# A change to a kernel

A Trainium2 kernel in Tile. Each change is traced through the code before it is run; then its result is given, and at the end why.

## The inputs

The reference program's inputs, by name, type and shape:

~~~text
x: float32 [16, 128, 256]
ctx_512: float32 [16, 128, 128]
itok_BxS2xS_0_7: int32 [16, 128, 128]
L0_attn_W_Q: float32 [16, 256, 64]
L0_attn_b_Q: float32 [16, 64]
L0_attn_W_K: float32 [16, 256, 64]
L0_attn_b_K: float32 [16, 64]
L0_attn_W_V: float32 [16, 256, 64]
L0_attn_b_V: float32 [16, 64]
L0_attn_W_O: float32 [16, 64, 256]
L0_attn_b_O: float32 [256]
L0_xattn_proj_in: float32 [8, 512, 256]
L0_xattn_proj_out: float32 [8, 256, 512]
L0_ffn_router_w: float32 [256, 16]
L0_ffn_wg_r: float32 [16, 256, 64]
L0_ffn_wu_r: float32 [16, 256, 64]
L0_ffn_wd_r: float32 [16, 64, 256]
L0_ffn_wg_s: float32 [2, 256, 128]
L0_ffn_wu_s: float32 [2, 256, 128]
L0_ffn_wd_s: float32 [2, 128, 256]
L1_attn_Wqkv: float32 [256, 768]
L1_attn_Wproj: float32 [256, 256]
L1_attn_bproj: float32 [256]
L1_xattn_Wq: float32 [256, 256]
L1_xattn_bq: float32 [256]
L1_xattn_Wk: float32 [128, 256]
L1_xattn_bk: float32 [256]
L1_xattn_Wv: float32 [128, 256]
L1_xattn_bv: float32 [256]
L1_xattn_Wo: float32 [256, 256]
L1_xattn_bo: float32 [256]
L1_ffn_gate_w: float32 [8, 256]
L1_ffn_gate_b: float32 [8]
L1_ffn_rms_w: float32 [8]
L1_ffn_w1: float32 [8, 256, 512]
L1_ffn_b1: float32 [8, 512]
L1_ffn_w2: float32 [8, 512, 256]
L1_ffn_b2: float32 [8, 256]
~~~

## The kernel

This version passes the check below. Parts that the changes do not touch are left out, as marked.

~~~python
from contextlib import ExitStack
import concourse.bass as bass
import concourse.tile as tile
from concourse import mybir
from concourse.masks import make_identity
from concourse._compat import with_exitstack
F32 = mybir.dt.float32
I32 = mybir.dt.int32
AF = mybir.ActivationFunctionType
ALU = mybir.AluOpType
AX = mybir.AxisListType
P = 128
D = 256
KC = D // P
NB = 16
GB = 4
# ... lines 17 to 38 stand in the diff
            out=x, in_=a["x"][g * GB:(g + 1) * GB].rearrange("b p d -> p b d")
        )
        return x
    def load_w(pool, name, *parts):
        w = pool.tile([P, 2048], F32, tag=pool.name, name=name)
        views, at = [], 0
        for part in parts:
            p_, r, c = part.shape
            v = w[:, at:at + r * c].rearrange("p (r c) -> p r c", r=r)
# ... lines 48 to 69 stand in the diff
    nc.gpsimd.memset(ones, 1.0)
    mhalf = cp.tile([P, GB], F32, tag="mhalf", name="mhalf")
    nc.gpsimd.memset(mhalf, -0.5)
    def keep_where(t, pattern, base, mult, fill):
        nc.gpsimd.affine_select(
            out=t, in_=t, pattern=pattern, compare_op=ALU.is_ge,
            fill=fill, base=base, channel_multiplier=mult,
        )
    def mask(name, fill, width):
        t = cp.tile([P, P], F32, tag=name, name=name)
        nc.gpsimd.memset(t, 3.0e38)
        if width is None:
            keep_where(t, [[-1, P]], 0, 1, fill)
        else:
            keep_where(t, [[-1, P]], width, 1, fill)
            keep_where(t, [[1, P]], width, -1, fill)
# ... lines 86 to 95 stand in the diff
    nc.gpsimd.memset(hm, 1.0)
    keep_where(hm, [[-16, 8]], 0, 1, 0.0)
    keep_where(hm, [[16, 8]], 15, -1, 0.0)
    nc.vector.tensor_tensor(hm4, hm[:, 0:4], hm[:, 4:8], ALU.add)
    nc.vector.tensor_reduce(even, hm.rearrange("p (r k) -> p k r", k=2), AX.X, ALU.add)
    order = cp.tile([P, GB, 16], F32, tag="order", name="order")
    nc.gpsimd.iota(
# ... lines 103 to 122 stand in the diff
    bp1 = spread("L1_attn_bproj")
    bq1 = const("bq1", [P, KC], a["L1_xattn_bq"])
    bk1 = const("bk1", [P, KC], a["L1_xattn_bk"])
    bv1 = spread("L1_xattn_bv")
    bo1 = spread("L1_xattn_bo")
    gw = const("gw", [P, KC, 8], a["L1_ffn_gate_w"])
    gb = spread("L1_ffn_gate_b")
# ... lines 130 to 148 stand in the diff
                nc.scalar.copy(xT[:, c, :], pt)
        return xT
    class Norm:
        def __init__(self, x):
            self.x = x
            self.mv = sp.tile([P, GB, 2], F32, tag="mv", name="mv")
        def bias(self, row):
# ... lines 156 to 162 stand in the diff
            else:
# ... lines 164 to 172 stand in the diff
            rstd = sp.tile([P, GB], F32, tag="rstd", name="rstd")
            nc.gpsimd.tensor_tensor(rstd, ve, mhalf, ALU.pow)
            for b in range(GB):
                nc.vector.tensor_scalar(
                    self.x[:, b, :], self.x[:, b, :],
                    self.mv[:, b, 0:1], rstd[:, b:b + 1], ALU.subtract, ALU.mult,
# ... lines 179 to 395 stand in the diff
        for c in range(KC):
            pq = bank("H")
            project(pq, w, slice(c * P, (c + 1) * P), xT)
            if bias is None:
                nc.vector.tensor_scalar(qT[:, c, :], pq, 0.25, None, ALU.mult)
            else:
                nc.vector.tensor_scalar(
                    qT[:, c, :], pq, bias[:, c:c + 1], 0.25, ALU.add, ALU.mult
                )
# ... lines 405 to 476 stand in the diff
        it = p2.tile([P, GB, P], I32, tag="it", name="it", bufs=1)
        nc.sync.dma_start(
            out=it, in_=a["itok_BxS2xS_0_7"][g * GB:(g + 1) * GB].rearrange("b k s -> k b s")
        )
# ... lines 481 to 503 stand in the diff
                nc.sync.dma_start(
                    out=held[4 * q + r:4 * q + r + 1, :], in_=sums[32 * r:32 * r + 1, :]
                )
            yield 1.0
        gates_of[g] = held
    def ensemble0(x, xT, g):
        gates = {}
        w_exp0 = {}
        def hidden(i):
            e, c = divmod(i, 4)
            if c == 0:
                w_exp0[e] = load_expert0(e)
                gates[e] = p2.tile([P, T], F32, tag="sg", name="gt")
                nc.sync.dma_start(
                    out=gates[e], in_=gates_of[g][e:e + 1, :].to_broadcast([P, T])
                )
            ph = bank("H")
            project(ph, w_exp0[e][0], slice(c * P, (c + 1) * P), xT)
            hT = p3.tile([P, T], F32, tag="hT", name="hT")
            nc.vector.scalar_tensor_tensor(
# ... lines 524 to 530 stand in the diff
        norm.done()
    def small(tag, n=16):
        return p2.tile([P, GB, n], F32, tag=tag, name=tag)
    def narrow(tag):
        return p2.tile([P, GB], F32, tag=tag, name=tag)
    def wide(t, n):
        return t.unsqueeze(2).to_broadcast([P, GB, n])
    def route(xT):
# ... lines 539 to 545 stand in the diff
        nm = narrow("r_nm")
        nc.vector.tensor_reduce(nm, pl, AX.X, ALU.max, negate=True)
        pr = small("r_p")
        nc.vector.tensor_tensor(pr, pl, wide(nm, 16), ALU.add)
        nc.scalar.activation(pr, pr, AF.Exp)
        tot = narrow("r_t")
        nc.vector.tensor_reduce(tot, pr, AX.X, ALU.add)
        nc.vector.reciprocal(tot, tot)
        nc.vector.tensor_tensor(pr, pr, wide(tot, 16), ALU.mult)
        def best(p, k):
            m = narrow(f"r_m{k}")
            nc.vector.tensor_reduce(m, p, AX.X, ALU.max)
            at = small(f"r_at{k}")
            nc.vector.tensor_tensor(at, p, wide(m, 16), ALU.is_equal)
            nc.vector.tensor_tensor(at, at, order, ALU.mult)
            first = narrow(f"r_f{k}")
            nc.vector.tensor_reduce(first, at, AX.X, ALU.min)
            one = small(f"r_o{k}")
            nc.vector.tensor_tensor(one, at, wide(first, 16), ALU.is_equal)
            return m, one
        m1, o1 = best(pr, 1)
        rest = small("r_rest")
        nc.vector.scalar_tensor_tensor(
            out=rest, in0=o1, scalar=-2.0, in1=pr, op0=ALU.mult, op1=ALU.add
        )
        m2, o2 = best(rest, 2)
        den = narrow("r_den")
        nc.vector.tensor_tensor(den, m1, m2, ALU.add)
        nc.vector.tensor_scalar(den, den, 1e-9, None, ALU.add)
        nc.vector.reciprocal(den, den)
        for m, o in ((m1, o1), (m2, o2)):
            nc.vector.tensor_tensor(m, m, den, ALU.mult)
# ... lines 578 to 587 stand in the diff
        nc.sync.dma_start(out=held, in_=comb)
# ... lines 589 to 613 stand in the diff
                    )
# ... lines 615 to 623 stand in the diff
        norm.done()
    def gate1(xT):
# ... lines 626 to 632 stand in the diff
        yield 0.9
        lo = small("g_l", 8)
        nc.vector.tensor_tensor(lo, pl, gb.unsqueeze(1).to_broadcast([P, GB, 8]), ALU.add)
        sq = small("g_s", 8)
        nc.vector.tensor_tensor(sq, lo, lo, ALU.mult)
        ms = narrow("g_ms")
        nc.vector.tensor_reduce(ms, sq, AX.X, ALU.add)
        nc.vector.tensor_scalar(ms, ms, 0.125, EPS_RMS, ALU.mult, ALU.add)
        rs = narrow("g_rs")
        nc.gpsimd.tensor_tensor(rs, ms, mhalf, ALU.pow)
        nc.vector.tensor_tensor(lo, lo, wide(rs, 8), ALU.mult)
        nc.vector.tensor_tensor(
            lo, lo, rms.unsqueeze(1).to_broadcast([P, GB, 8]), ALU.mult
        )
        nm = narrow("g_nm")
        nc.vector.tensor_reduce(nm, lo, AX.X, ALU.max, negate=True)
        nc.vector.tensor_tensor(lo, lo, wide(nm, 8), ALU.add)
        nc.scalar.activation(lo, lo, AF.Exp, scale=2.0)
        g = p2.tile([P, GB], F32, tag="g_g", name="g_g", bufs=4)
        nc.vector.tensor_reduce(g, lo, AX.X, ALU.add)
        nc.vector.reciprocal(g, g)
        den = narrow("g_d")
        nc.vector.tensor_scalar(den, g, 1e-6, None, ALU.add)
        nc.vector.reciprocal(den, den)
        nc.vector.tensor_tensor(g, g, den, ALU.mult)
        return g
    def experts1(x, xT, ng):
        w_exp1 = {}
        def hidden(i):
            e, c = divmod(i, 4)
            if c == 0:
                w_exp1[e] = load_expert1(e)
            ph = bank("H")
            project(ph, w_exp1[e][0], slice(c * P, (c + 1) * P), xT)
            hT = p3.tile([P, T], F32, tag="hT", name="hT")
            nc.scalar.activation(hT, ph, AF.Gelu, bias=b1[:, i:i + 1])
            return hT
        norm = Norm(x)
        for b in range(GB):
            nc.vector.scalar_tensor_tensor(
# ... lines 673 to 704 stand in the diff
        elif number == 3:
            yield from attention1(x, xT)
        elif number == 4:
            yield from cross1(x, xT, g)
        else:
            yield from experts1(x, xT, extra[g])
            nc.sync.dma_start(
# ... lines 712 to 761 stand in the diff
    def chunks(w):
        *lead, k, n = w.shape
        w = w.reshape(*lead, k // P, P, n)
        return np.swapaxes(w, -3, -2)
    def heads(w):
        return np.transpose(w, (1, 0, 2)).reshape(w.shape[1], -1)
    o = {k: v[k] for k in ("x", "ctx_512", "itok_BxS2xS_0_7")}
    for k in ("W_Q", "W_K", "W_V"):
        o[f"L0_attn_{k}"] = chunks(heads(v[f"L0_attn_{k}"]))
    o["L0_attn_W_O"] = chunks(v["L0_attn_W_O"].reshape(-1, D))
    for k in ("b_Q", "b_K"):
        o[f"L0_attn_{k}"] = v[f"L0_attn_{k}"].reshape(8, P).T
    o["L0_attn_b_V"] = v["L0_attn_b_V"].reshape(1, -1)
    o["L0_attn_b_O"] = v["L0_attn_b_O"].reshape(1, -1)
# ... lines 776 to 778 left out
    for k in ("wg_r", "wu_r", "wg_s", "wu_s"):
        o[f"L0_ffn_{k}"] = chunks(heads(v[f"L0_ffn_{k}"]))
    for k in ("wd_r", "wd_s"):
        o[f"L0_ffn_{k}"] = chunks(v[f"L0_ffn_{k}"].reshape(-1, D))
    o["L1_attn_Wqkv"] = chunks(v["L1_attn_Wqkv"])
    o["L1_attn_Wproj"] = chunks(v["L1_attn_Wproj"])
# ... lines 785 to 787 left out
    o["L1_xattn_Wo"] = chunks(v["L1_xattn_Wo"])
# ... lines 789 to 800 left out
def kernel(**inputs):
# ... lines 802 to 804 left out
    arrays, args = {}, {}
    for name, t in _layouts(inputs).items():
        arrays[f"in_{name}"] = t
        args[name] = nc.dram_tensor(
# ... lines 809 to 815 left out
~~~

## The check

Each version is built for the chip and then run in the instruction-level simulator with its race detector on. The run must end, and the outputs must be finite and agree with the reference within bounds. A version can fail by a data race, a semaphore race, a deadlock, NaN or inf, wrong values, a read of memory that it has not written, or a refusal by the build. The simulator fills memory that was never written with NaN and refuses most reads of bytes that still belong to an earlier tile. Tile gives a tile its slot at its first write; tiles of one tag take their slots in the order in which the code first writes them, while other ready work may be reordered; a deadlock over slots is found when the kernel is built.

## Change 1, to the kernel above

~~~diff
--- before.py
+++ after.py
@@ -17,22 +17,28 @@
 NG = NB // GB
 T = GB * P
 NH = 16
-LAG = 2
 EPS = 1e-5
 EPS_RMS = 2.0 ** -23
 @with_exitstack
 def kernel_body(ctx: ExitStack, tc: tile.TileContext, a: dict, out: bass.AP):
     nc = tc.nc
     cp = ctx.enter_context(tc.tile_pool(name="const", bufs=1))
-    wp = ctx.enter_context(tc.tile_pool(name="weights", bufs=3))
+    wp = ctx.enter_context(tc.tile_pool(name="dense", bufs=3))
+    ap = ctx.enter_context(tc.tile_pool(name="attn", bufs=2))
     xp = ctx.enter_context(tc.tile_pool(name="acts", bufs=NG))
     p2 = ctx.enter_context(tc.tile_pool(name="p2", bufs=2))
     p3 = ctx.enter_context(tc.tile_pool(name="p3", bufs=3))
-    dp = ctx.enter_context(tc.tile_pool(name="dram", bufs=2, space=bass.MemoryType.DRAM))
+    p4 = ctx.enter_context(tc.tile_pool(name="p4", bufs=4))
+    dp = ctx.enter_context(tc.tile_pool(name="dram", bufs=NG, space=bass.MemoryType.DRAM))
     sp = ctx.enter_context(tc.tile_pool(name="small", bufs=4))
     ps = ctx.enter_context(tc.tile_pool(name="psum", bufs=2, space=bass.MemoryType.PSUM))
     def bank(tag):
         return ps.tile([P, T], F32, tag=tag, name=f"ps{tag}")
+    def mm(*args, **kw):
+        return tc.keep_in_program_order(nc.tensor.matmul(*args, **kw))
+    def transpose(out_, in_):
+        n = in_.shape[0]
+        return tc.keep_in_program_order(nc.tensor.transpose(out_, in_, ident[:n, :n]))
     def load_x(g):
         x = xp.tile([P, GB, D], F32, tag="x", name="x")
         nc.sync.dma_start(
@@ -48,22 +54,28 @@
             nc.sync.dma_start(out=v, in_=part)
             views.append(v)
             at += r * c
-        return views if len(views) > 1 else views[0]
-    first = ExitStack()
-    f1 = first.enter_context(tc.tile_pool(name="first1", bufs=4))
-    f3 = first.enter_context(tc.tile_pool(name="first3", bufs=1))
-    fz = first.enter_context(tc.tile_pool(name="firstz", bufs=4))
-    f2 = first.enter_context(tc.tile_pool(name="first2", bufs=2))
-    xs = [load_x(0)]
-    wq0 = load_w(f1, "wq0", a["L0_attn_W_Q"])
-    wk0 = load_w(f1, "wk0", a["L0_attn_W_K"])
-    wv0 = load_w(f1, "wv0", a["L0_attn_W_V"])
-    xs += [load_x(g) for g in range(1, NG)]
-    wo0 = load_w(f1, "wo0", a["L0_attn_W_O"])
+        return views
+    def load_quad(j):
+        cols = slice(j * D, (j + 1) * D)
+        return load_w(
+            ap, f"wquad{j}", a["L0_attn_W_Q"][:, :, cols], a["L0_attn_W_K"][:, :, cols],
+            a["L0_attn_W_V"][:, :, cols], a["L0_attn_W_O"][:, 2 * j:2 * j + 2, :],
+        )
     def load_expert0(e):
         return load_w(wp, f"we0_{e}", a["L0_xattn_proj_in"][e], a["L0_xattn_proj_out"][e])
     def load_expert1(e):
         return load_w(wp, f"we1_{e}", a["L1_ffn_w1"][e], a["L1_ffn_w2"][e])
+    def load_experts(t):
+        if t == 0:
+            return load_w(wp, "ws", a["L0_ffn_wg_s"], a["L0_ffn_wu_s"], a["L0_ffn_wd_s"])
+        cols = slice((t - 1) * D, t * D)
+        return load_w(
+            wp, f"wr{t}", a["L0_ffn_wg_r"][:, :, cols], a["L0_ffn_wu_r"][:, :, cols],
+            a["L0_ffn_wd_r"][:, 2 * t - 2:2 * t, :],
+        )
+    xs = [load_x(0)]
+    first_quad = load_quad(0)
+    xs += [load_x(g) for g in range(1, NG)]
     ident = cp.tile([P, P], F32, tag="ident", name="ident")
     make_identity(nc, ident)
     ones = cp.tile([P, P], F32, tag="ones", name="ones")
@@ -86,10 +98,6 @@
         return t
     causal = mask("causal", -100000.0, None)
     band = mask("band", -1000000000.0, 8)
-    half = cp.tile([P, 2], F32, tag="half", name="half")
-    nc.gpsimd.memset(half, 1.0)
-    keep_where(half, [[-64, 2]], 0, 1, 0.0)
-    keep_where(half, [[64, 2]], 63, -1, 0.0)
     hm = cp.tile([P, 8], F32, tag="hm", name="hm")
     hm4 = cp.tile([P, 4], F32, tag="hm4", name="hm4")
     even = cp.tile([P, 2], F32, tag="even", name="even")
@@ -103,20 +111,17 @@
         order, pattern=[[0, GB], [1, 16]], base=-16, channel_multiplier=0,
         allow_small_or_imprecise_dtypes=True,
     )
-    def const(name, shape, src, pool=None):
-        t = (pool or cp).tile(shape, F32, tag=name, name=name)
+    def const(name, shape, src):
+        t = cp.tile(shape, F32, tag=name, name=name)
         nc.gpsimd.dma_start(out=t, in_=src)
         return t
-    def spread(name, pool=None):
+    def spread(name):
         n = a[name].shape[1]
-        return const("b_" + name, [P, n], a[name].to_broadcast([P, n]), pool)
+        return const("b_" + name, [P, n], a[name].to_broadcast([P, n]))
     bq0 = const("bq0", [P, 8], a["L0_attn_b_Q"])
     bk0 = const("bk0", [P, 8], a["L0_attn_b_K"])
-    bk0h = cp.tile([P, 2, 8], F32, tag="bk0h", name="bk0h")
-    for h in range(2):
-        nc.vector.tensor_scalar(bk0h[:, h, :], bk0, half[:, h:h + 1], None, ALU.mult)
-    bv0 = spread("L0_attn_b_V", f3)
-    bo0 = spread("L0_attn_b_O", f3)
+    bv0 = spread("L0_attn_b_V")
+    bo0 = spread("L0_attn_b_O")
     ctxs = cp.tile([P, NB, P], F32, tag="ctx", name="ctx")
     nc.gpsimd.dma_start(out=ctxs, in_=a["ctx_512"].rearrange("b k s -> k b s"))
     rw = const("rw", [P, KC, 16], a["L0_ffn_router_w"])
@@ -130,19 +135,53 @@
     rms = spread("L1_ffn_rms_w")
     b1 = const("b1", [P, 32], a["L1_ffn_b1"])
     b2 = const("b2", [8, D], a["L1_ffn_b2"])
-    b2sum = cp.tile([P, D], F32, tag="b2sum", name="b2sum")
-    pb = bank("H")[:, :D]
-    nc.tensor.matmul(pb, lhsT=ones[0:8, :], rhs=b2, start=True, stop=True)
-    nc.vector.tensor_copy(b2sum, pb)
+    UNTIL = "until"
+    class Stream:
+        def __init__(self, gen):
+            self.gen, self.at, self.can, self.share, self.over = gen, 0.0, None, 0.0, False
+    class Weaver:
+        def __init__(self):
+            self.now = 0.0
+            self.short = []
+        def piece(self, t):
+            t.can = None
+            try:
+                got = next(t.gen)
+            except StopIteration:
+                t.over = True
+                return 0.0
+            if callable(got):
+                t.can = got
+            elif isinstance(got, tuple):
+                t.at = got[1]
+            else:
+                self.now += got
+                return got
+            return 0.0
+        def weave(self, main, side=None, us=(1.0, 1.0)):
+            main.share = 0.0
+            if side is not None:
+                side.share = 0.0
+            while not main.over:
+                mains = [t for t in (main, side) if t is not None and not t.over]
+                free = [t for t in self.short + mains if t.can is None or t.can()]
+                assert free, "nothing can go on"
+                ready = [t for t in free if t.at <= self.now]
+                if ready:
+                    t = min(ready, key=lambda t: (t in mains, t.share))
+                else:
+                    t = min(free, key=lambda t: t.at)
+                t.share += self.piece(t) / us[t is side]
+                if t.over and t in self.short:
+                    self.short.remove(t)
+    weaver = Weaver()
     def transposed(x, xT=None):
         if xT is None:
             xT = xp.tile([P, KC, T], F32, tag="xT", name="xT")
         for c in range(KC):
             pt = bank("H")
             for b in range(GB):
-                nc.tensor.transpose(
-                    pt[:, b * P:(b + 1) * P], x[:, b, c * P:(c + 1) * P], ident
-                )
+                transpose(pt[:, b * P:(b + 1) * P], x[:, b, c * P:(c + 1) * P])
             if c == 0:
                 nc.vector.tensor_copy(xT[:, c, :], pt)
             else:
@@ -156,7 +195,7 @@
             nc.gpsimd.tensor_tensor(
                 self.x, self.x, row.unsqueeze(1).to_broadcast([P, GB, D]), ALU.add
             )
-        def add(self, b, y, scale=None):
+        def add(self, b, y, scale=None, last=True):
             r = self.x[:, b, :]
             if scale is None:
                 nc.vector.tensor_tensor(r, y, r, ALU.add)
@@ -164,9 +203,10 @@
                 nc.vector.scalar_tensor_tensor(
                     out=r, in0=y, scalar=scale, in1=r, op0=ALU.mult, op1=ALU.add
                 )
-            st = sp.tile([P, 6], F32, tag="st", name="st")
-            nc.vector.bn_stats(st, r)
-            nc.vector.bn_aggr(self.mv[:, b, :], st)
+            if last:
+                st = sp.tile([P, 6], F32, tag="st", name="st")
+                nc.vector.bn_stats(st, r)
+                nc.vector.bn_aggr(self.mv[:, b, :], st)
         def done(self):
             ve = sp.tile([P, GB], F32, tag="ve", name="ve")
             nc.vector.tensor_scalar(ve, self.mv[:, :, 1], EPS, None, ALU.add)
@@ -179,217 +219,215 @@
                 )
     def project(pt, w, cols, xT):
         for c in range(KC):
-            nc.tensor.matmul(
-                pt, lhsT=w[:, c, cols], rhs=xT[:, c, :], start=c == 0, stop=c == KC - 1
-            )
-    def softmax(s, mask):
-        if mask is not None:
-            sm = p3.tile([P, 4, P], F32, tag="s", name="sm")
-            nc.vector.tensor_tensor(sm, s, mask.unsqueeze(1).to_broadcast([P, 4, P]), ALU.min)
-            s = sm
-        nmax = sp.tile([P, 4], F32, tag="nmax", name="nmax")
-        nc.vector.tensor_reduce(nmax, s, AX.X, ALU.max, negate=True)
-        e = p3.tile([P, 4, P], F32, tag="p", name="e", bufs=4)
-        total = sp.tile([P, 4], F32, tag="total", name="total")
-        for h in range(4):
+            mm(pt, lhsT=w[:, c, cols], rhs=xT[:, c, :], start=c == 0, stop=c == KC - 1)
+    def values(xT, w, k, evict):
+        v = p2.tile([P, GB, D], F32, tag="v", name="v")
+        for b in range(0, GB, 2):
+            pv = bank("H").rearrange("p (b f) -> p b f", b=2)
+            for i in range(2):
+                for c in range(k):
+                    mm(
+                        pv[:, i, :], lhsT=xT[:, c, (b + i) * P:(b + i + 1) * P],
+                        rhs=w[:, c, :], start=c == 0, stop=c == k - 1,
+                    )
+            evict(v[:, b:b + 2, :], pv)
+            yield 0.86 * k
+        return v
+    def softmax(s, seen):
+        n = 2 * s.shape[2]
+        if seen is not None:
+            sm = p2.tile([P, n, P], F32, tag="s", name="sm")
+            nc.vector.tensor_tensor(
+                sm.rearrange("p (s h) k -> p s h k", s=2), s,
+                seen.unsqueeze(1).unsqueeze(1).to_broadcast([P, 2, n // 2, P]), ALU.min,
+            )
+        nmax = sp.tile([P, n], F32, tag="nmax", name="nmax")
+        if seen is not None:
+            nc.vector.tensor_reduce(nmax, sm, AX.X, ALU.max, negate=True)
+        else:
+            nc.vector.tensor_reduce(
+                nmax.rearrange("p (s h) -> p s h", s=2), s, AX.X, ALU.max, negate=True
+            )
+        e = p3.tile([P, n, P], F32, tag="p", name="e")
+        total = sp.tile([P, n], F32, tag="total", name="total")
+        for h in range(n):
             nc.scalar.activation(
-                e[:, h, :], s[:, h, :], AF.Exp, bias=nmax[:, h:h + 1],
-                accum_out=total[:, h:h + 1],
-            )
-        inv = sp.tile([P, 4], F32, tag="inv", name="inv")
+                e[:, h, :], sm[:, h, :] if seen is not None else s[:, h // (n // 2), h % (n // 2), :],
+                AF.Exp, bias=nmax[:, h:h + 1], accum_out=total[:, h:h + 1],
+            )
+        inv = sp.tile([P, n], F32, tag="inv", name="inv")
         nc.vector.reciprocal(inv, total)
-        nc.gpsimd.tensor_tensor(e, e, inv.unsqueeze(2).to_broadcast([P, 4, P]), ALU.mult)
+        nc.gpsimd.tensor_tensor(e, e, inv.unsqueeze(2).to_broadcast([P, n, P]), ALU.mult)
         return e
     def weights_T(e):
         pt = bank("O").rearrange("p (h q) -> p h q", h=4)
         for h in range(4):
-            nc.tensor.transpose(pt[:, h, :], e[:, h, :], ident)
-        eT = p3.tile([P, 4, P], F32, tag="pt", name="eT", bufs=4)
+            transpose(pt[:, h, :], e[:, h, :])
+        eT = p4.tile([P, 4, P], F32, tag="pt", name="eT")
         nc.scalar.copy(eT, pt)
         return eT
-    def together(first, *steps):
-        for step in steps:
-            tc.add_manual_dep(
-                first.ins, step.ins.name,
-                mybir.DependencyInfo(mybir.DependencyClass.Sync, mybir.DependencyReason.DATA),
-                reason="together",
-            )
-    GAP = "gap"
-    class Stream:
-        def __init__(self, gen, us):
-            self.gen, self.us, self.done, self.at, self.can = gen, us, 0.0, 0.0, None
-    class Weaver:
-        def __init__(self):
-            self.now = 0.0
-            self.short = []
-        def piece(self, t):
-            t.can = None
-            try:
-                got = next(t.gen)
-            except StopIteration:
-                return False
-            if callable(got):
-                t.can = got
-            elif isinstance(got, tuple):
-                t.at = self.now + got[1]
-            else:
-                self.now += got
-                t.done += got
-            return True
-        def weave(self, *streams):
-            live = list(streams)
-            while live:
-                free = [t for t in self.short + live if t.can is None or t.can()]
-                assert free, "nothing can go on"
-                ready = [t for t in free if t.at <= self.now]
-                if ready:
-                    t = min(ready, key=lambda t: (t in live, t.done / t.us))
-                else:
-                    t = min(free, key=lambda t: t.at)
-                if not self.piece(t):
-                    (live if t in live else self.short).remove(t)
-    def pipelined(first, second, units, lag=LAG):
-        ahead = []
-        for u in units:
-            ahead.append((u, (yield from first(u))))
-            if len(ahead) > lag:
-                u0, got = ahead.pop(0)
-                yield from second(u0, got)
-        for u0, got in ahead:
-            yield from second(u0, got)
-    def attention0(x, xT, tag):
+    def attention0(x, xT, g):
         norm = Norm(x)
         norm.bias(bo0)
-        qkv = {}
-        zT = [None] * 4
+        heads = {}
         def project_quad(j):
+            wq, wk, wv, wo = first_quad if g == 0 and j == 0 else load_quad(j)
             qT = p2.tile([P, 2, T], F32, tag="qT", name="qT")
-            kT = f2.tile([P, 2, 2, T], F32, tag="kT", name="kT")
-            v = p2.tile([P, GB, D], F32, tag="v", name="v")
+            kT = p2.tile([P, 2, T], F32, tag="kT", name="kT")
             for i in range(2):
                 c = 2 * j + i
-                cols = slice(c * P, (c + 1) * P)
+                cols = slice(i * P, (i + 1) * P)
                 pq = bank("H")
-                project(pq, wq0, cols, xT)
+                project(pq, wq, cols, xT)
                 nc.vector.tensor_scalar(
                     qT[:, i, :], pq, bq0[:, c:c + 1], 0.125, ALU.add, ALU.mult
                 )
                 pk = bank("H")
-                project(pk, wk0, cols, xT)
-                for h in range(2):
-                    nc.scalar.activation(
-                        kT[:, i, h, :], pk, AF.Identity,
-                        bias=bk0h[:, h, c:c + 1], scale=half[:, h:h + 1],
+                project(pk, wk, cols, xT)
+                nc.scalar.activation(kT[:, i, :], pk, AF.Identity, bias=bk0[:, c:c + 1])
+                yield 3.44
+            def with_bias(v, pv):
+                nc.vector.tensor_tensor(
+                    v, pv, bv0[:, j * D:(j + 1) * D].unsqueeze(1).to_broadcast([P, 2, D]),
+                    ALU.add,
+                )
+            v = yield from values(xT, wv, KC, with_bias)
+            heads[j] = qT, kT, v, wo
+        def scores(j, b):
+            qT, kT, _, _ = heads[j]
+            at = slice(b * P, (b + 1) * P)
+            s = ps.tile([P, 2, T], F32, tag="S", name="psS", bufs=1)[:, :, :D].rearrange(
+                "p s (i k) -> p s i k", i=2
+            )
+            for i in range(2):
+                for k in range(2):
+                    rows = slice(64 * k, 64 * k + 64)
+                    mm(
+                        s[:, k, i, :], lhsT=qT[rows, i, at], rhs=kT[rows, i, at],
+                        start=True, stop=True,
                     )
-                yield 3.44
-            cols = slice(j * D, (j + 1) * D)
-            for b in range(0, GB, 2):
-                pv = bank("H").rearrange("p (b f) -> p b f", b=2)
+            return softmax(s, causal)
+        def output(j, b, zT):
+            po = bank("H")[:, :D]
+            for i in range(2):
+                mm(po, lhsT=zT[:, i, :], rhs=heads[j][3][:, i, :], start=i == 0, stop=i == 1)
+            norm.add(b, po, last=j == 3)
+        yield from project_quad(0)
+        units = [(j, b) for j in range(4) for b in range(GB)]
+        e, eT, zT, at = {}, {}, {}, {}
+        ahead = None
+        for n in range(len(units) + 5):
+            if n < 16:
+                j, b = units[n]
+                e[n] = scores(j, b)
+                at["e", n] = weaver.now + 9.0
+                yield 0.6
+                if b == 0 and j < 3:
+                    ahead = project_quad(j + 1)
+                if ahead is not None:
+                    got = next(ahead, None)
+                    if b == 3:
+                        rest = [t for t in ahead]
+                        got = (got or 0.0) + sum(rest)
+                        ahead = None
+                    yield got
+            m = n - 2
+            if m in e:
+                yield UNTIL, at["e", m]
+                eT[m] = weights_T(e.pop(m))
+                at["t", m] = weaver.now + 2.5
+                yield 0.5
+            m = n - 5
+            if m in zT:
+                yield UNTIL, at["z", m]
+                output(*units[m], zT.pop(m))
+                yield 0.86
+            m = n - 4 if n < 16 else n - 4
+            if m in eT:
+                j, b = units[m]
+                yield UNTIL, at["t", m]
+                pz = bank("O")[:, :D].rearrange("p (c q) -> p c q", c=2)
+                got = eT.pop(m)
                 for i in range(2):
-                    for c in range(KC):
-                        nc.tensor.matmul(
-                            pv[:, i, :], lhsT=xT[:, c, (b + i) * P:(b + i + 1) * P],
-                            rhs=wv0[:, c, cols], start=c == 0, stop=c == KC - 1,
+                    for k in range(2):
+                        h = 2 * i + k
+                        mm(
+                            pz[64 * k:64 * k + 64, i, :],
+                            lhsT=heads[j][2][:, b, 64 * h:64 * h + 64], rhs=got[:, 2 * k + i, :],
+                            start=True, stop=True,
                         )
-                nc.vector.tensor_tensor(
-                    v[:, b:b + 2, :], pv,
-                    bv0[:, cols].unsqueeze(1).to_broadcast([P, 2, D]), ALU.add,
-                )
-                yield 1.72
-            qkv[j] = qT, kT, v
-        def scores(u):
-            j, b = u
-            if b == 0:
-                yield from project_quad(j)
-            qT, kT, _ = qkv[j]
-            s = bank("S").rearrange("p (h k) -> p h k", h=4)
-            at = slice(b * P, (b + 1) * P)
-            for i in range(2):
-                nc.tensor.matmul(
-                    s[:, 2 * i:2 * i + 2, :], lhsT=qT[:, i, at], rhs=kT[:, i, :, at],
-                    start=True, stop=True,
-                )
-            got = softmax(s, causal)
-            yield 0.86
-            return got
-        def values(u, e):
-            j, b = u
-            eT = weights_T(e)
-            yield 0.5
-            pz = bank(tag)[:, :D].rearrange("p (c q) -> p c q", c=2)
-            for h in range(4):
-                nc.tensor.matmul(
-                    pz[64 * (h % 2):64 * (h % 2) + 64, h // 2, :],
-                    lhsT=qkv[j][2][:, b, 64 * h:64 * h + 64], rhs=eT[:, h, :],
-                    start=True, stop=True,
-                )
-            if b == 0:
-                zT[j] = fz.tile([P, 2, T], F32, tag="zT", name="zT")
-            nc.scalar.copy(zT[j][:, :, b * P:(b + 1) * P], pz)
-            yield 0.5
-            if j == 3:
-                po = bank("H")[:, :D]
-                for c in range(8):
-                    nc.tensor.matmul(
-                        po, lhsT=zT[c // 2][:, c % 2, b * P:(b + 1) * P], rhs=wo0[:, c, :],
-                        start=c == 0, stop=c == 7,
-                    )
-                norm.add(b, po)
-                yield 3.5
-        yield from pipelined(scores, values, [(j, b) for j in range(4) for b in range(GB)])
+                zT[m] = p3.tile([P, 2, P], F32, tag="z", name="zT")
+                nc.scalar.copy(zT[m], pz)
+                at["z", m] = weaver.now + 2.5
+                yield 0.6
+        assert not e and not eT and not zT
         norm.done()
-    def attention16(x, qT, kT, v, wo, bo, mask):
+    def attention16(x, qT, kT, v, wo, bo, seen):
         norm = Norm(x)
         norm.bias(bo)
-        zs = {}
-        def scores(u):
-            b, c = u
+        def scores(b, c):
             at = slice(b * P, (b + 1) * P)
-            kb = later["kb"].tile([P, 4, P], F32, tag="kb", name="kb")
+            kb = p2.tile([P, 4, P], F32, tag="kb", name="kb")
             nc.gpsimd.tensor_tensor(
                 kb, kT[:, c, at].unsqueeze(1).to_broadcast([P, 4, P]),
                 hm4.unsqueeze(2).to_broadcast([P, 4, P]), ALU.mult,
             )
-            got = [bank("S") for _ in range(2)]
-            for k, s in enumerate(got):
+            yield UNTIL, weaver.now + 2.0
+            s = ps.tile([P, 2, T], F32, tag="S", name="psS", bufs=1)
+            for k in range(2):
                 rows = slice(64 * k, 64 * k + 64)
-                nc.tensor.matmul(
-                    s, lhsT=qT[rows, c, at], rhs=kb[rows].rearrange("p h k -> p (h k)"),
+                mm(
+                    s[:, k, :], lhsT=qT[rows, c, at], rhs=kb[rows].rearrange("p h k -> p (h k)"),
                     start=True, stop=True,
                 )
-            got = [softmax(s.rearrange("p (h k) -> p h k", h=4), mask) for s in got]
-            yield 0.9
-            return got
-        def values(u, got):
-            b, c = u
-            eT = [weights_T(e) for e in got]
-            yield 1.0
+            return softmax(s.rearrange("p s (h k) -> p s h k", h=4), seen)
+        def weigh(b, c, eT):
             pz = bank("O")[:, :D].rearrange("p (k q) -> p k q", k=2)
             for r in range(4):
                 rows = slice(32 * r, 32 * r + 32)
-                nc.tensor.matmul(
+                mm(
                     pz[rows], lhsT=v[:, b, c * P + 32 * r:c * P + 32 * r + 32],
                     rhs=eT[r // 2][:, 2 * (r % 2):2 * (r % 2) + 2, :],
                     start=True, stop=True,
                 )
             if c == 0:
-                zs[b] = p2.tile([P, 2, P], F32, tag="z", name="zT16")
+                zT[b] = p3.tile([P, 2, P], F32, tag="z", name="zT16")
             half_z = p2.tile([P, P], F32, tag="hz", name="hz")
             nc.scalar.activation(half_z, pz[:, 0, :], AF.Copy, scale=even[:, 0:1])
             nc.vector.scalar_tensor_tensor(
-                out=zs[b][:, c, :], in0=pz[:, 1, :], scalar=even[:, 1:2], in1=half_z,
+                out=zT[b][:, c, :], in0=pz[:, 1, :], scalar=even[:, 1:2], in1=half_z,
                 op0=ALU.mult, op1=ALU.add,
             )
-            yield 0.5
-            if c == 1:
-                po = bank("H")[:, :D]
-                for k in range(KC):
-                    nc.tensor.matmul(
-                        po, lhsT=zs[b][:, k, :], rhs=wo[:, k, :], start=k == 0, stop=k == KC - 1
-                    )
-                norm.add(b, po)
-                yield 0.9
-        yield from pipelined(scores, values, [(b, c) for b in range(GB) for c in range(2)], 1)
+        def output(b):
+            po = bank("H")[:, :D]
+            for k in range(KC):
+                mm(po, lhsT=zT[b][:, k, :], rhs=wo[:, k, :], start=k == 0, stop=k == KC - 1)
+            norm.add(b, po)
+        units = [(b, c) for b in range(GB) for c in range(2)]
+        e, eT, zT, at = {}, {}, {}, {}
+        for n in range(len(units) + 4):
+            if n < 8:
+                e[n] = yield from scores(*units[n])
+                at["e", n] = weaver.now + 14.0
+                yield 1.06
+            m = n - 1
+            if m in e:
+                yield UNTIL, at["e", m]
+                got = e.pop(m)
+                eT[m] = [weights_T(got[:, 4 * k:4 * k + 4, :]) for k in range(2)]
+                at["t", m] = weaver.now + 3.5
+                yield 1.0
+            m = n - 3
+            if ("z", m) in at and units[m][1] == 1:
+                yield UNTIL, at["z", m]
+                output(units[m][0])
+                yield 0.86
+            m = n - 2
+            if m in eT:
+                yield UNTIL, at["t", m]
+                weigh(*units[m], eT.pop(m))
+                at["z", m] = weaver.now + 3.0
+                yield 0.63
         norm.done()
     def queries16(xT, w, bias):
         qT = p2.tile([P, KC, T], F32, tag="qT", name="qT")
@@ -405,72 +443,54 @@
             yield 1.72
         return qT
     def attention1(x, xT):
-        wqkv, wo = w_attn1
+        wqkv, wo = load_w(ap, "wa1", a["L1_attn_Wqkv"], a["L1_attn_Wproj"])
         qT = yield from queries16(xT, wqkv, None)
-        kT = later["p2"].tile([P, KC, T], F32, tag="kT16", name="kT")
+        kT = p2.tile([P, KC, T], F32, tag="kT", name="kT")
         for c in range(KC):
             pk = bank("H")
             project(pk, wqkv, slice(D + c * P, D + (c + 1) * P), xT)
             nc.scalar.copy(kT[:, c, :], pk)
             yield 1.72
-        v = p2.tile([P, GB, D], F32, tag="v", name="v")
-        for b in range(0, GB, 2):
-            pv = bank("H").rearrange("p (b f) -> p b f", b=2)
-            for i in range(2):
-                for c in range(KC):
-                    nc.tensor.matmul(
-                        pv[:, i, :], lhsT=xT[:, c, (b + i) * P:(b + i + 1) * P],
-                        rhs=wqkv[:, c, 2 * D:3 * D], start=c == 0, stop=c == KC - 1,
-                    )
-            nc.scalar.copy(v[:, b:b + 2, :], pv)
-            yield 1.72
+        v = yield from values(xT, wqkv[:, :, 2 * D:3 * D], KC, nc.scalar.copy)
         yield from attention16(x, qT, kT, v, wo, bp1, band)
     def cross1(x, xT, g):
-        wq, wk, wv, wo = w_cross1
-        qT = yield from queries16(xT, wq, bq1)
+        wq, wk, wv, wo = load_w(
+            ap, "wx1", a["L1_xattn_Wq"], a["L1_xattn_Wk"], a["L1_xattn_Wv"], a["L1_xattn_Wo"]
+        )
         pc = bank("H")
         for b in range(GB):
-            nc.tensor.transpose(pc[:, b * P:(b + 1) * P], ctxs[:, g * GB + b, :], ident)
-        cT = p3.tile([P, T], F32, tag="s", name="cT")
-        nc.vector.tensor_copy(cT, pc)
-        kT = later["p2"].tile([P, KC, T], F32, tag="kT16", name="kT")
+            transpose(pc[:, b * P:(b + 1) * P], ctxs[:, g * GB + b, :])
+        cT = p2.tile([P, 1, T], F32, tag="s", name="cT")
+        nc.vector.tensor_copy(cT[:, 0, :], pc)
+        yield 0.5
+        qT = yield from queries16(xT, wq, bq1)
+        kT = p2.tile([P, KC, T], F32, tag="kT", name="kT")
         for c in range(KC):
             pk = bank("H")
-            nc.tensor.matmul(
-                pk, lhsT=wk[:, 0, c * P:(c + 1) * P], rhs=cT, start=True, stop=True
-            )
+            mm(pk, lhsT=wk[:, 0, c * P:(c + 1) * P], rhs=cT[:, 0, :], start=True, stop=True)
             nc.scalar.activation(kT[:, c, :], pk, AF.Identity, bias=bk1[:, c:c + 1])
             yield 0.86
-        v = p2.tile([P, GB, D], F32, tag="v", name="v")
-        for b in range(0, GB, 2):
-            pv = bank("H").rearrange("p (b f) -> p b f", b=2)
-            for i in range(2):
-                nc.tensor.matmul(
-                    pv[:, i, :], lhsT=cT[:, (b + i) * P:(b + i + 1) * P], rhs=wv[:, 0, :],
-                    start=True, stop=True,
-                )
+        def with_bias(v, pv):
             nc.vector.tensor_tensor(
-                v[:, b:b + 2, :], pv, bv1.unsqueeze(1).to_broadcast([P, 2, D]), ALU.add
-            )
-            yield 0.86
+                v, pv, bv1.unsqueeze(1).to_broadcast([P, 2, D]), ALU.add
+            )
+        v = yield from values(cT, wv, 1, with_bias)
         yield from attention16(x, qT, kT, v, wo, bo1, None)
     def accumulate(hidden, down, n, us):
         sums = [bank("M").rearrange("p (b d) -> p b d", b=2) for _ in range(2)]
         acc = [sums[b // 2][:, b % 2, :] for b in range(GB)]
         held = hidden(0)
-        yield 1.72
+        yield us
         for i in range(n):
             ahead = hidden(i + 1) if i + 1 < n else None
+            yield us
             for b in range(GB):
-                got = nc.tensor.matmul(
+                mm(
                     acc[b], lhsT=held[:, b * P:(b + 1) * P], rhs=down(i),
-                    start=i == 0 and b % 2 == 0, stop=i == n - 1,
-                    skip_group_check=True,
-                )
-                if i == 0:
-                    tc.keep_in_program_order(got)
+                    start=i == 0 and b % 2 == 0, stop=i == n - 1, skip_group_check=True,
+                )
             held = ahead
-            yield us
+            yield 1.72
         return acc
     gates_of = {}
     def gates0(g):
@@ -481,23 +501,21 @@
         cx = ctxs[:, g * GB:(g + 1) * GB, :].rearrange("p b s -> p (b s)")
         held = dp.tile([8, T], F32, tag="gates", name="gatesd", bufs=NG)
         for q in range(2):
-            chose, steps = [], []
+            chose = []
             for r in range(4):
-                t = p3.tile([P, T], F32, tag="cw", name="chose", bufs=4)
-                steps.append(nc.vector.scalar_tensor_tensor(
+                t = p4.tile([P, T], F32, tag="cw", name="chose")
+                nc.vector.scalar_tensor_tensor(
                     out=t, in0=it.rearrange("p b s -> p (b s)"), scalar=float(4 * q + r), in1=cx,
                     op0=ALU.is_equal, op1=ALU.mult,
-                ))
+                )
                 chose.append(t)
-            yield GAP, 3.5
+            yield UNTIL, weaver.now + 3.5
             pg = bank("H")
             for r in range(4):
-                step = nc.tensor.matmul(
+                mm(
                     pg[32 * r:32 * r + 32, :], lhsT=ones[:, :32], rhs=chose[r],
                     start=True, stop=True,
                 )
-                if r == 0:
-                    together(step, steps[-1])
             sums = p3.tile([P, T], F32, tag="hT", name="sums")
             nc.scalar.copy(sums, pg)
             for r in range(4):
@@ -524,7 +542,7 @@
                 out=hT, in0=ph, scalar=0.0, in1=gates[e], op0=ALU.max, op1=ALU.mult
             )
             return hT
-        acc = yield from accumulate(hidden, lambda i: w_exp0[i // 4][1][:, i % 4, :], 32, 3.44)
+        acc = yield from accumulate(hidden, lambda i: w_exp0[i // 4][1][:, i % 4, :], 32, 1.72)
         norm = Norm(x)
         for b in range(GB):
             norm.add(b, acc[b])
@@ -539,7 +557,7 @@
         pl = bank("H")[:, :GB * 16].rearrange("p (b e) -> p b e", b=GB)
         for b in range(GB):
             for c in range(KC):
-                nc.tensor.matmul(
+                mm(
                     pl[:, b, :], lhsT=xT[:, c, b * P:(b + 1) * P], rhs=rw[:, c, :],
                     start=c == 0, stop=c == KC - 1,
                 )
@@ -578,10 +596,10 @@
             nc.vector.tensor_tensor(o, o, wide(m, 16), ALU.mult)
         nc.vector.tensor_tensor(o1, o1, o2, ALU.add)
         yield 0.9
-        yield GAP, 9.0
+        yield UNTIL, weaver.now + 9.0
         pt = bank("H")[0:16, :]
         for b in range(GB):
-            nc.tensor.transpose(pt[:, b * P:(b + 1) * P], o1[:, b, :], ident)
+            transpose(pt[:, b * P:(b + 1) * P], o1[:, b, :])
         comb = p3.tile([16, T], F32, tag="hT", name="comb")
         nc.vector.tensor_copy(comb, pt)
         held = dp.tile([16, T], F32, tag="comb", name="combd", bufs=4)
@@ -589,25 +607,25 @@
         yield 0.5
         return held
     def experts0(x, xT, comb):
-        wgr, wur, wdr = w_ffn0
-        wgs, wus, wds = w_shared0
+        w = {}
         def hidden(i):
-            shared = i < 2
-            j = i if shared else i - 2
-            cols = slice(j * P, (j + 1) * P)
+            t = i // 2
+            if i % 2 == 0:
+                w[t] = load_experts(t)
+            cols = slice((i % 2) * P, (i % 2 + 1) * P)
             pg = bank("H")
-            project(pg, wgs if shared else wgr, cols, xT)
+            project(pg, w[t][0], cols, xT)
             pu = bank("H")
-            project(pu, wus if shared else wur, cols, xT)
+            project(pu, w[t][1], cols, xT)
             sg = p2.tile([P, T], F32, tag="sg", name="sg")
             nc.scalar.activation(sg, pg, AF.Silu)
             hT = p3.tile([P, T], F32, tag="hT", name="hT")
-            if shared:
+            if t == 0:
                 nc.vector.tensor_tensor(hT, sg, pu, ALU.mult)
             else:
-                cw = p3.tile([P, T], F32, tag="cw", name="cw", bufs=4)
+                cw = p4.tile([P, T], F32, tag="cw", name="cw")
                 for k in range(2):
-                    e = 2 * j + k
+                    e = 2 * i - 4 + k
                     nc.sync.dma_start(
                         out=cw[k * 64:(k + 1) * 64, :],
                         in_=comb[e:e + 1, :].to_broadcast([64, T]),
@@ -615,9 +633,7 @@
                 nc.vector.tensor_tensor(sg, sg, pu, ALU.mult)
                 nc.gpsimd.tensor_tensor(hT, sg, cw, ALU.mult)
             return hT
-        acc = yield from accumulate(
-            hidden, lambda i: wds[:, i, :] if i < 2 else wdr[:, i - 2, :], 10, 5.16
-        )
+        acc = yield from accumulate(hidden, lambda i: w[i // 2][2][:, i % 2, :], 10, 3.44)
         norm = Norm(x)
         for b in range(GB):
             norm.add(b, acc[b])
@@ -626,7 +642,7 @@
         pl = bank("H")[:, :GB * 8].rearrange("p (b e) -> p b e", b=GB)
         for b in range(GB):
             for c in range(KC):
-                nc.tensor.matmul(
+                mm(
                     pl[:, b, :], lhsT=xT[:, c, b * P:(b + 1) * P], rhs=gw[:, c, :],
                     start=c == 0, stop=c == KC - 1,
                 )
@@ -673,32 +689,30 @@
                 out=x[:, b, :], in0=b2sum, scalar=ng[:, b:b + 1], in1=x[:, b, :],
                 op0=ALU.mult, op1=ALU.add,
             )
-        acc = yield from accumulate(
-            hidden, lambda i: w_exp1[i // 4][1][:, i % 4, :], 32, 3.44
-        )
+        acc = yield from accumulate(hidden, lambda i: w_exp1[i // 4][1][:, i % 4, :], 32, 1.72)
         for b in range(GB):
             norm.add(b, acc[b], ng[:, b:b + 1])
         norm.done()
-    later = {}
-    weaver = Weaver()
-    xTs = [transposed(x) for x in xs]
-    written = [0] * NG
+    xTs = [None] * NG
+    written = [-1] * NG
     extra = [None] * NG
     def tail(number, g):
-        yield GAP, 6.0
-        transposed(xs[g], xTs[g])
+        if number >= 0:
+            yield UNTIL, weaver.now + 7.0
+        xTs[g] = transposed(xs[g], xTs[g])
         yield 0.9
-        if number in (1, 4):
-            yield GAP, 1.5
+        if number == 0:
+            yield from gates0(g)
+        elif number in (1, 4):
+            yield UNTIL, weaver.now + 2.5
             extra[g] = yield from (route if number == 1 else gate1)(xTs[g])
-        written[g] += 1
+        written[g] = number
     def run(number, g):
-        yield lambda: written[g] == number
+        yield lambda: written[g] == number - 1
         x, xT = xs[g], xTs[g]
         if number == 0:
-            yield from attention0(x, xT, "M" if g == 0 else "O")
+            yield from attention0(x, xT, g)
         elif number == 1:
-            yield lambda: g in gates_of
             yield from ensemble0(x, xT, g)
         elif number == 2:
             yield from experts0(x, xT, extra[g])
@@ -712,50 +726,31 @@
                 out=out[g * GB:(g + 1) * GB].rearrange("b p d -> p b d"), in_=x
             )
             return
-        weaver.short.append(Stream(tail(number, g), 1.0))
-    COST = (84.0, 119.0, 53.0, 33.0, 28.0, 110.0)
-    def late_gates(g):
-        yield lambda: weaver.now > 30.0 and (g == 0 or written[g - 1] > 0)
-        yield from gates0(g)
-    def side_by_side(attentions, dense):
-        def chain(layers):
-            for layer in layers:
-                yield from run(*layer)
-        sides = [
-            Stream(chain(layers), share * sum(COST[n] for n, _ in layers))
-            for layers, share in ((attentions, 0.85), (dense, 1.0)) if layers
-        ]
-        weaver.weave(*sides)
-    for g in range(NG):
-        weaver.short.append(Stream(late_gates(g), 1.0))
-    side_by_side([(0, 0)], [])
-    side_by_side([(0, 1)], [(1, 0)])
-    side_by_side([(0, 2)], [(1, 1)])
-    side_by_side([(0, 3)], [(1, 2)])
-    first.close()
-    for name, bufs in (("w4", 4), ("w2", 2), ("p2", 2), ("kb", 3)):
-        later[name] = ctx.enter_context(
-            tc.tile_pool(name="later_" + name, bufs=bufs, reuse_waits="tile")
-        )
-    w_ffn0 = [
-        load_w(later["w4"], n, a[f"L0_ffn_{n}"]) for n in ("wg_r", "wu_r", "wd_r")
-    ]
-    w_shared0 = load_w(
-        later["w4"], "ws", a["L0_ffn_wg_s"], a["L0_ffn_wu_s"], a["L0_ffn_wd_s"]
-    )
-    w_attn1 = load_w(later["w2"], "wa1", a["L1_attn_Wqkv"], a["L1_attn_Wproj"])
-    w_cross1 = load_w(
-        later["w2"], "wx1", a["L1_xattn_Wq"], a["L1_xattn_Wk"], a["L1_xattn_Wv"],
-        a["L1_xattn_Wo"]
-    )
-    side_by_side([], [(1, 3), (2, 0)])
-    side_by_side([(3, 0)], [(2, 1)])
-    side_by_side([(3, 1)], [(2, 2)])
-    side_by_side([(4, 0)], [(2, 3)])
-    side_by_side([(3, 2), (4, 1)], [(5, 0)])
-    side_by_side([(3, 3), (4, 2)], [(5, 1)])
-    side_by_side([(4, 3)], [(5, 2)])
-    side_by_side([], [(5, 3)])
+        weaver.short.append(Stream(tail(number, g)))
+    def chain(*layers):
+        for layer in layers:
+            yield from run(*layer)
+    def sum_biases():
+        pb = bank("H")[:, :D]
+        mm(pb, lhsT=ones[0:8, :], rhs=b2, start=True, stop=True)
+        nc.vector.tensor_copy(b2sum, pb)
+        yield 0.5
+    b2sum = cp.tile([P, D], F32, tag="b2sum", name="b2sum")
+    weaver.short += [Stream(tail(-1, g)) for g in range(NG)]
+    dense = Stream(chain(
+        (1, 0), (2, 0), (1, 1), (2, 1), (1, 2), (2, 2), (1, 3), (2, 3),
+        (5, 0), (5, 1), (5, 2), (5, 3),
+    ))
+    weaver.weave(Stream(chain((0, 0))))
+    weaver.short.append(Stream(sum_biases()))
+    weaver.weave(Stream(chain((0, 1))), dense, (81.0, 110.0))
+    weaver.weave(Stream(chain((0, 2))), dense, (81.0, 106.0))
+    weaver.weave(Stream(chain((0, 3))), dense, (81.0, 106.0))
+    weaver.weave(Stream(chain((3, 0), (4, 0))), dense, (68.0, 110.0))
+    weaver.weave(Stream(chain((3, 1), (4, 1))), dense, (68.0, 106.0))
+    weaver.weave(Stream(chain((3, 2), (4, 2))), dense, (68.0, 106.0))
+    weaver.weave(Stream(chain((3, 3), (4, 3))), dense, (68.0, 110.0))
+    weaver.weave(dense)
 def _layouts(inputs):
     import numpy as np
     v = {k: np.asarray(t) for k, t in inputs.items()}
~~~

### Trace

1. The diff in order.
- Pools: `wp` renamed "dense", bufs 3; new `ap` "attn", bufs 2; new `p4`, bufs 4; `dp` bufs NG. `mm` and `transpose` wrap every PE instruction in `tc.keep_in_program_order`.
- Loads: `load_quad(j)` puts W_Q, W_K, W_V and W_O slices in one `ap` tile; `load_experts(t)` does the same in `wp`. The `first` pools go.
- Constants: `half` and `bk0h` go; `bv0`, `bo0` move to `cp`.
- `Weaver`, `Stream`: times become absolute; one main and one side stream.
- `Norm.add` gains `last`. `values` is shared. `softmax` takes both halves of `s`.
- `attention0`: rewritten around `project_quad`, `scores`, `output`. `S` becomes one [P, 2, T] tile, bufs=1.
- `attention16`, `attention1`, `cross1`: same style; weights come from `ap`.
- `accumulate`, `gates0`, `route`, `experts0`: reordered yields, streamed weights, `together` removed.
- Driver: `tail(-1, g)`, `sum_biases`, a new weave sequence.

2. PSUM banks. `H`, `O` and `M` take 2 slots of 2 KiB each, which is 6 banks. `S` is 2 × 512 × 4 = 4096 bytes in one slot, which is 2 banks. The total is 8, exactly what the chip has.

3. Do the two row tiles of `scores` meet in one bank? `rows = slice(64 * k, 64 * k + 64)` gives two row tiles, and the Trainium skill says that two row tiles may not write one bank together. The output is `s[:, k, i, :]`, where k steps by T, a whole bank. Row tile 0 writes the first bank and row tile 1 the second. The same holds for `s[:, k, :]` in `attention16`.

4. Head order in `softmax`. For `causal`, `s` is [P, 2, 2, 128], so n = 4 and slot 2k+i holds head 2i+k. The read `got[:, 2 * k + i, :]` with `h = 2 * i + k` picks the same head. For n = 8 without a mask, `s[:, h // 4, h % 4, :]` stays inside shape [P, 2, 4, 128]. The masked `tensor_tensor` has three free dims, [2, n/2, 128], which fits the 3-D patterns the Trainium skill gives that instruction.

5. Shapes of the streamed weights. A quad is 4 × 512 = 2048 columns, equal to the tile. `load_experts` uses 3 × 512 = 1536. For i = 2, `e = 2 * i - 4 + k` gives 0 and 1; for i = 9 it gives 14 and 15. `2 * t - 2:2 * t` runs from 0:2 to 6:8. All in range.

6. Start of the driver: can `run(0, g)` read `xTs[g]` as None? `written` starts at -1, so `lambda: written[g] == number - 1` is true from the outset and does not guard. The pick is `min(ready, key=lambda t: (t in mains, t.share))`, which prefers `short`, and `tail(-1, g)` has no UNTIL. All four tails therefore finish before the main stream's first piece. `xTs` is set by then.

7. Now the slots of `ap` in `attention0` for g = 0. `load_w` makes one tile with `tag=pool.name`, so quads share the tag "attn" with 2 slots.
- Before the loop: `yield from project_quad(0)` uses `first_quad`, slot 0.
- n = 0: `if b == 0 and j < 3: ahead = project_quad(j + 1)`, then `next(ahead, None)`: `load_quad(1)` takes slot 1.
- n = 4, unit (1, 0): `project_quad(2)` is started, and its first line is `load_quad(2)`. Both slots are held, so it needs quad 0's slot.

8. When is quad 0 released? Its last reader is not a projection. `heads[j] = qT, kT, v, wo` keeps the fourth view of the same tile, and `output` reads it: `rhs=heads[j][3][:, i, :]`. For units 0 to 3 (j = 0) `output` is called with `m = n - 5`, so at n = 5, 6, 7 and 8. The release of quad 0 therefore waits for the matmuls of `output(0, 3, ...)`, written at n = 8.

9. Can those matmuls run before the projection of quad 2, written at n = 4? Both go through `mm`, that is `tc.keep_in_program_order`, so the n = 8 matmul stands behind `project(pq, wq, cols, xT)` of n = 4. That projection reads `wq` of quad 2, whose DMA needs the slot. The cycle is: projection of quad 2 → load of quad 2 → release of quad 0 → `output` of unit 3 → projection of quad 2.

10. Does the cycle hang on the builder's exact reading of `keep_in_program_order`? A second link gives the same order. `pq` and `po` are both `bank("H")`, and tiles of one tag are first written in code order. The `pq` of quad 2 comes before the `po` of unit 3, so that `po` cannot be written first either. The weaver cannot alter it: `attention0` is one generator, and n = 4 always precedes n = 8 in it. The UNTIL values only move other streams around it, and in the first weave only the short tails exist beside it.

11. Is a slot freed in some other way? `load_w` allocates a single `w`, and Q, K, V and O are views of it, so finishing the projections of quad 0 at the start frees nothing. `ap` has `bufs=2` and the printed `tile` call gives no override. Nothing closes the cycle.

12. The `v` tile shows the same shape. `p2` has 2 slots; quad 2's `v` is first written at n = 6 and needs quad 0's `v`, last read by unit 3 at `m = n - 4`, so n = 7. In trip 7 the second `pv` and the `po` of unit 2 both precede that read, and the two `pv` tiles awaiting eviction would fill both `H` slots. `qT` and `kT` are free by then: the scores of unit 3 stand at n = 3.

13. Remaining places. `wp` with 3 slots: expert e+1 is loaded at a `hidden` one step ahead of the last `down` of e, so two are live. `hT` has 3 slots with `held` and `ahead` live; `sums` and `comb` are released by DMAs. In `accumulate` only `b % 2 == 0` at i = 0 starts, one start per `M` bank, and program order keeps it first. `b2sum` is queued before the second weave, long before `experts1`. `gates0` now runs inside `tail(0, g)` before `written[g]` moves, which replaces the `g in gates_of` wait.

14. Weighing. The shape, bank and index questions close. The 2-slot quad pool does not: the third quad is demanded four trips before the first quad's last reader, on a PE queue held in program order. It is met on every schedule, and since slot waits are resolved at build, the build should report it before any value is computed. The forecast is a deadlock.

Verdict before the run: it deadlocks (chance of passing: 4 in 100).

### Result

The version deadlocked.

~~~text
DeadlockException: Deadlock detected!
Tile wquad2_387 (needed by I-388, InstDMACopy from kernel.py::54) is waiting for a slot of tag 'attn' of pool 'attn' (bufs=2); all of that tag's slots are held by wquad0_86, wquad1_265.
Tile chose_1044 (needed by I-1045, InstTensorScalarPtr from kernel.py::507) is waiting for a slot of tag 'cw' of pool 'p4' (bufs=4); all of that tag's slots are held by chose_1000, chose_994, chose_996, chose_998.
Tile we0_3_1335 (needed by I-1336, InstDMACopy from kernel.py::54) is waiting for a slot of tag 'dense' of pool 'dense' (bufs=3); all of that tag's slots are held by we0_0_1098, we0_1_1135, we0_2_1202.
Tile it_2153 (needed by I-2154, InstDMACopy from kernel.py::498) is waiting for a slot of tag 'it' (without tag= or offset=, a tile's tag is its name) of pool 'p2' (bufs=1); all of that tag's slots are held by it_991.
If the tiles on a line above must be live at the same time, raise bufs= for their tag or give some of them another tag.
  line 807, in kernel: with tile.TileContext(nc) as tc:
~~~

## Trying a fix

Steps 7 to 9 found this fault: wquad2_387 waits for 'attn' of pool 'attn' (bufs=2), held by wquad0_86 and wquad1_265. Three slots alone would move it to quad 3, loaded in trip 8 before unit 3's output; so that output must move too. Step 12's v needs a third slot likewise.

~~~diff
--- before.py
+++ after.py
@@ -25,5 +25,5 @@
     cp = ctx.enter_context(tc.tile_pool(name="const", bufs=1))
     wp = ctx.enter_context(tc.tile_pool(name="dense", bufs=3))
-    ap = ctx.enter_context(tc.tile_pool(name="attn", bufs=2))
+    ap = ctx.enter_context(tc.tile_pool(name="attn", bufs=3))
     xp = ctx.enter_context(tc.tile_pool(name="acts", bufs=NG))
     p2 = ctx.enter_context(tc.tile_pool(name="p2", bufs=2))
@@ -222,5 +222,5 @@
             mm(pt, lhsT=w[:, c, cols], rhs=xT[:, c, :], start=c == 0, stop=c == KC - 1)
     def values(xT, w, k, evict):
-        v = p2.tile([P, GB, D], F32, tag="v", name="v")
+        v = p2.tile([P, GB, D], F32, tag="v", name="v", bufs=3)
         for b in range(0, GB, 2):
             pv = bank("H").rearrange("p (b f) -> p b f", b=2)
@@ -318,4 +318,9 @@
         ahead = None
         for n in range(len(units) + 5):
+            m = n - 5
+            if m in zT:
+                yield UNTIL, at["z", m]
+                output(*units[m], zT.pop(m))
+                yield 0.86
             if n < 16:
                 j, b = units[n]
@@ -338,9 +343,4 @@
                 at["t", m] = weaver.now + 2.5
                 yield 0.5
-            m = n - 5
-            if m in zT:
-                yield UNTIL, at["z", m]
-                output(*units[m], zT.pop(m))
-                yield 0.86
             m = n - 4 if n < 16 else n - 4
             if m in eT:
~~~

In trip 4, quads 0, 1 and 2 fit three slots; in trip 8, unit 3's output precedes quad 3's load. The third v slot lets pv leave PSUM before trip 7 reads the oldest v. The slots add 8 KiB and 4 KiB per partition, for an estimated total near 190 KiB of about 208. The other three waits look like consequences of the stalled PE order. A fault in the later interleaving, or left-out allocations, remain the risk. Chance of passing: 72 in 100.

The patched version passed the check.

The run confirms the two extra slots with the earlier `output`; nothing was run on a chip, and no hunk was tested alone. The patch cures the fault for the check and keeps the streaming and the enforcement of written order on the PE. It gives up an estimated 12 KiB per partition and the slack between `nc.scalar.copy(zT[m], pz)` and its reader. "that output must move too" is too strong: moving the projection later would also serve. "Step 12's v needs a third slot likewise" is also more than was shown: once `output` has moved, the `po` of unit 2 precedes the second `pv`, so step 12's count no longer gives that cycle, and two `v` slots with the moved `output` were not run.

## Why change 1 failed

The deciding rule: a tile's slot returns only after the last reader of any view of it, and with PE instructions kept in written order that reader, if it is itself a PE instruction, has to be written before the first PE instruction that needs the reused slot. It comes from the code and the build's message.

Before the change, the four attention weights lay whole in `f1`, with `bufs=4`, so no quad asked for a slot again; the attention matmuls were not held in program order either.

On a chip. The build stops while the instructions are being ordered, so no program exists and nothing reaches a chip.

The trace in hindsight. Steps 7 to 11 decided it and hold: the third quad is asked for at n = 4, and quad 0's last reader stands at n = 8. They did not mention that quad 3 at n = 8 meets the same ordering. The second fault, step 12's `v`, recounts from the code, but the message does not name it and no run isolates it; the patched version gives `v` three slots. The patched version keeps the lines that steps 2 to 6 judge and passes.

To carry over. When resident weights become streamed tiles in a pool of few slots, take the last reader of any view of each tile and check, under enforced program order, that it is written before the first instruction that needs the reused slot.
